# A change to a kernel

A Trainium2 kernel in raw Bass. Each change is traced through the code before it is run; then its result is given, and at the end why.

## The inputs

From the reference program:

~~~python
kernel_name = 'mk_adaln_d1_jaxref_r4_0fc955'
~~~

The reference program's inputs, by name, type and shape:

~~~text
L0_attn_x: float32 [2, 2048, 256]
L0_attn_ln_w: float32 [256]
L0_attn_ln_b: float32 [256]
L0_attn_f_W_in: float32 [1024, 256]
L0_attn_f_W_conv: float32 [512, 4]
L0_attn_f_b_conv: float32 [512]
L0_attn_f_W_x: float32 [48, 512]
L0_attn_f_W_dt: float32 [512, 16]
L0_attn_f_b_dt: float32 [512]
L0_attn_f_A_log: float32 [512, 16]
L0_attn_f_D: float32 [512]
L0_attn_f_W_out: float32 [256, 512]
L0_attn_b_W_in: float32 [1024, 256]
L0_attn_b_W_conv: float32 [512, 4]
L0_attn_b_b_conv: float32 [512]
L0_attn_b_W_x: float32 [48, 512]
L0_attn_b_W_dt: float32 [512, 16]
L0_attn_b_b_dt: float32 [512]
L0_attn_b_A_log: float32 [512, 16]
L0_attn_b_D: float32 [512]
L0_attn_b_W_out: float32 [256, 512]
L0_ffn_gate_w: float32 [8, 256]
L0_ffn_w1: float32 [8, 256, 256]
L0_ffn_b1: float32 [8, 256]
L0_ffn_w2: float32 [8, 256, 256]
L0_ffn_b2: float32 [8, 256]
L0_ffn_w3: float32 [8, 256, 256]
L0_ffn_b3: float32 [8, 256]
L0_ffn_sw1: float32 [512, 256]
L0_ffn_sw2: float32 [512, 256]
L0_ffn_sw3: float32 [256, 512]
L0_c: float32 [2, 256]
L0_wmod: float32 [256, 1536]
~~~

## The kernel

This version passes the check below. Parts that the changes do not touch are left out, as marked.

~~~python
from contextlib import ExitStack
import concourse.bass as bass
from concourse import mybir
ALU = mybir.AluOpType
ACT = mybir.ActivationFunctionType
AX_X = mybir.AxisListType.X
F32 = mybir.dt.float32
BF16 = mybir.dt.bfloat16
P = 128
BATCH, SEQ, DM = 2, 2048, 256
DI = 2 * DM
DS = 16
DR = DM // 16
TAPS = 4
HALO = TAPS - 1
TB = 512
NBLK = BATCH * SEQ // TB
SEG = SEQ // TB
NT = TB // P
KD = DM // P
NC = DI // P
GN = 4
NG = DS // GN
UNITS = NC * NG
STEPS = 2 * NBLK
NE = 8
BIG = 3.4e38
EPS = 1e-5
ROWS = 2 * DS
G_USES = (
    [("weight", e) for e in range(4)] + [("T", 0), ("weight", 4), ("weight", 5), ("gate", 0), ("weight", 6), ("weight", 7)],
    [("mask", e) for e in range(4)] + [("T", 1)] + [("mask", e) for e in (4, 5, 6, 7)] + [("wmT", 1)])
G_FIRST = ([("T", 0), ("gate", 0)], [("T", 1), ("wmT", 1)])
H_USES = 2 * NE + NC
Y_USES = 2 * NE
ROUTE = 10
STEP_USES = (
    [("out", 0, 0), ("out", 1, 1), ("xp", 0, 0), ("xp", 1, 1), ("xp", 2, 0), ("xp", 3, 1)]
    + [("z", c, c % 2) for c in range(NC)]
    + [("xdbl", 0, 0), ("dt", 0, 1), ("dt", 1, 0), ("dt", 2, 1), ("dt", 3, 0)])
XP_AT = [(5, 0), (5, 2), (7, 1), (8, 0)]
DT_AT = [(12, 0), (12, 2), (13, 0), (13, 2)]
FIRST_USES = [u for u in STEP_USES if u[0] in ("xp", "xdbl", "dt")]
def uses_of_step(step):
    if step == -1:
        return FIRST_USES
    if step == STEPS:
        return [u for u in STEP_USES if u[0] == "out"]
    own = [u for u in STEP_USES if u[0] in ("out", "z")]
    uses = own if step == STEPS - 1 else STEP_USES
    return [u for u in uses if u[0] != "out"] if step == 0 else uses
def bank_use(step, kind, index):
    bank = [u[2] for u in STEP_USES if u[:2] == (kind, index)][0]
    of_bank = lambda uses: [u[:2] for u in uses if u[2] == bank]
    if isinstance(step, int):
        return bank, (sum(len(of_bank(uses_of_step(k))) for k in range(-1, step))
                      + of_bank(uses_of_step(step)).index((kind, index)))
    mine = of_bank(STEP_USES)
    return bank, len(of_bank(FIRST_USES)) - 1 + len(mine) * step + mine.index((kind, index))
def mixer_and_experts(nc, A, out):
    with ExitStack() as top:
        sem = lambda name: top.enter_context(nc.semaphore(name))
        dram = lambda name, shape: nc.dram_tensor(name, shape, F32, kind="Internal").ap()
# ... lines 64 to 67 left out
        psum = top.enter_context(nc.psum_tensor("psum", [P, 8, TB], F32))
        keep = lambda name, shape, dt=F32: top.enter_context(nc.sbuf_tensor(name, shape, dt))
# ... lines 70 to 73 left out
        sb2 = lambda name, shape, dt=F32: mix.enter_context(nc.sbuf_tensor(name, shape, dt))
# ... lines 75 to 80 left out
        b_conv = sb2("b_conv", [P, 2, NC])
        b_dt = sb2("b_dt", [P, 2, NC])
        d_skip = sb2("d_skip", [P, 2, NC])
        limits = sb2("limits", [P, NBLK, 2])
        pre = ExitStack()
        sb1 = lambda name, shape, dt=F32: pre.enter_context(nc.sbuf_tensor(name, shape, dt))
# ... lines 87 to 94 left out
        X = sb1("X", [P, NBLK * NT, DM])
        H = sb1("H", [P, NBLK * NT, DM])
        stats = sb1("stats", [P, NBLK * NT, 6])
        mv = sb1("mv", [P, 2, NBLK * NT, 2])
        var_eps = sb1("var_eps", [P, 2, NBLK * NT])
        rstd = sb1("rstd", [P, 2, NBLK * NT])
        minus_half = sb1("minus_half", [P, SEG * NT])
        xnT_out = sb1("xnT_out", [P, 2, KD, TB])
        pre.close()
        xnT = sb2("xnT", [P, 2, KD, TB])
        xc = sb2("xc", [P, 2, NC, TB])
        dt = sb2("dt", [P, 2, NC, TB])
        sp_tmp = sb2("sp_tmp", [P, 2, TB])
        t_blk = sp_tmp[:, :, :].rearrange("p a b -> p (a b)")
        xp = sb2("xp", [P, 2, TB + HALO])
        halo = sb2("halo", [P, 2, NC, HALO])
        limit_now = sb2("limit_now", [P, 2, 2])
        sz = sb2("sz", [P, NC, TB])
        b_wide = sb2("b_wide", [P, 2, DS, TB])
        dbu = sb2("dbu", [P, 2, GN, TB])
        hst = sb2("hst", [P, 4, GN, TB])
        state = sb2("state", [P, 2, UNITS * GN])
        x_dbl = sb2("x_dbl", [48, TB])
        mix.close()
        PS_A, PS_U, PS_Y, PS_P = 0, 4, 5, 6
        ffn = ExitStack()
        sb3 = lambda name, shape, dt_=F32: ffn.enter_context(nc.sbuf_tensor(name, shape, dt_))
# ... lines 122 to 190 left out
        bank_free = [sem("bank_free0"), sem("bank_free1")]
        xp_head = sem("xp_head")
        xp_body = sem("xp_body")
        halo_saved = sem("halo_saved")
        conv_step = sem("conv_step")
        conv_done = sem("conv_done")
        xc_done = sem("xc_done")
        bc_stored = sem("bc_stored")
        rows_loaded = [[sem(f"rows_loaded{k}{g}") for g in range(NG)] for k in range(2)]
        sp_step = sem("sp_step")
        sp_done = sem("sp_done")
        dt_done = sem("dt_done")
        dtu_done = sem("dtu_done")
        exp_done = sem("exp_done")
        mult_done = sem("mult_done")
        scan_done = sem("scan_done")
        limit_set = sem("limit_set")
        prod_done = sem("prod_done")
        state_saved = sem("state_saved")
# ... lines 210 to 252 left out
        def meet(eng, n):
            eng.drain().then_inc(phase, 1)
            eng.wait_ge(phase, 5 * n)
        def time_order(ap, backward):
            return ap[:, ::-1] if backward else ap
        def wait_apart(eng):
            eng.sem_inc(waited, 1)
        def filled(eng, S, kind, index):
            bank, before = bank_use(S, kind, index)
            eng.wait_ge(bank_full[bank], before + 1)
            return PS_P + bank
        def drained(eng, S, kind, index):
            bank, before = bank_use(S, kind, index)
            eng.wait_ge(bank_free[bank], before + 1)
        def rows_ready(eng, is_c, g, q):
            eng.wait_ge(rows_loaded[is_c][g], 16 * (q + 1))
        def take_bank(pe, S, kind, index):
            bank, before = bank_use(S, kind, index)
            if not (isinstance(before, int) and before == 0):
                pe.wait_ge(bank_free[bank], before)
            return bank
        def run_steps(eng, step):
            step(0, 0, 0)
            step(0, 1, 1)
            with eng.Fori(1, NBLK - 1) as i:
                step(i, 0, 2 * i)
                step(i, 1, 2 * i + 1)
            step(NBLK - 1, 0, STEPS - 2)
            step(NBLK - 1, 1, STEPS - 1)
        def is_first(q):
            return isinstance(q, int) and q == 0
        def is_last(q):
            return isinstance(q, int) and q == STEPS - 1
        def run_blocks(eng, body):
            body(0, 0)
            body(1, 1)
            with eng.Fori(1, NBLK // 2 - 1) as k:
                for half in range(2):
                    body(half, 2 * k + half)
            body(0, NBLK - 2)
            body(1, NBLK - 1)
        def g_count(i, kind, index, bank):
            if isinstance(i, int) and i == -1:
                return G_FIRST[bank].index((kind, index))
            uses = G_USES[bank]
            if isinstance(i, int) and i == NBLK - 1:
                uses = [u for u in uses if u not in G_FIRST[bank]]
            return len(G_FIRST[bank]) + len(G_USES[bank]) * i + uses.index((kind, index))
        def g_bank(kind, index):
            return {"T": index, "gate": 0, "weight": 0, "mask": 1, "wmT": 1}[kind]
        def g_filled(eng, i, kind, index):
            bank = g_bank(kind, index)
            eng.wait_ge(g_full[bank], g_count(i, kind, index, bank) + 1)
        def g_drained(eng, i, kind, index):
            bank = g_bank(kind, index)
            eng.wait_ge(g_free[bank], g_count(i, kind, index, bank) + 1)
        def g_take(pe, i, kind, index):
            bank = g_bank(kind, index)
            before = g_count(i, kind, index, bank)
            if not (isinstance(before, int) and before == 0):
                pe.wait_ge(g_free[bank], before)
        @block.sync
        def _(sp):
# ... lines 316 to 344 left out
            def block_of(i, D):
                if D == 0:
                    return i
                return (i // SEG) * SEG + (SEG - 1 - i % SEG)
            def load_xnT(i, D):
                wait_apart(sp)
                sp.dma_start(xnT[:, D].rearrange("p k t -> p (k t)"),
                             xnT_dram[bass.ds(block_of(i, D), 1)].rearrange("k p n -> (k p) n")
                             ).then_inc(xnT_loaded[D], 16)
            def store_rows(q, D):
                drained(sp, q - 1, "xdbl", 0)
                sp.dma_start(bc_dram[D].rearrange("a (r t) -> (a r) t", r=ROWS), x_dbl[0:ROWS, :]
                             ).then_inc(bc_stored, 16)
            def spread_rows(is_c, g, q, D):
                if g == 0 and not is_c:
                    sp.wait_ge(bc_stored, 16 * (q + 1))
                    wait_apart(sp)
                if not is_first(q):
                    sp.wait_ge(prod_done if is_c else mult_done, UNITS * (q - 1) + UNITS - NG + g + 1)
                at = (DS * is_c + GN * g) * TB
                sp.dma_start(b_wide[:, is_c, g * GN:(g + 1) * GN, :].rearrange("p n t -> p (n t)"),
                             bc_dram[D, :, at:at + GN * TB].broadcast_to((P, GN * TB))
                             ).then_inc(rows_loaded[is_c][g], 16)
            def spread_first_rows(q, D):
                store_rows(q, D)
                for is_c, g in ((0, 0), (0, 1), (0, 2), (1, 0), (0, 3), (1, 1)):
                    spread_rows(is_c, g, q, D)
            def load_sum(i, D, q):
                if not is_first(q):
                    sp.wait_ge(t_stored, 16 * q)
                    wait_apart(sp)
                sp.wait_ge(dt_done, NC * (q + (1 if is_last(q) else 2)))
                wait_apart(sp)
                sp.dma_start(t_blk, t_dram[bass.ds(block_of(i, D), 1)].rearrange("k p n -> (k p) n")
                             ).then_inc(t_loaded, 16)
            def store_sum(i, D, q):
                drained(sp, q + 1, "out", 1)
                wait_apart(sp)
                sp.dma_start(t_dram[bass.ds(block_of(i, D), 1)].rearrange("k p n -> (k p) n"), t_blk
                             ).then_inc(t_stored, 16)
            load_xnT(0, 0)
            load_xnT(0, 1)
            spread_first_rows(0, 0)
            def step(i, D, q):
                before = (i if D else i - 1, 1 - D, q - 1)
                if not is_first(q):
                    load_sum(*before)
                for g in (2, 3):
                    spread_rows(1, g, q, D)
                if not is_first(q):
                    store_sum(*before)
                if not (isinstance(q, int) and q + 2 >= STEPS):
                    filled(sp, q, "z", 3)
                    load_xnT(i + 1, D)
                if not is_last(q):
                    spread_first_rows(q + 1, 1 - D)
            run_steps(sp, step)
            load_sum(NBLK - 1, 1, STEPS - 1)
            store_sum(NBLK - 1, 1, STEPS - 1)
            sp.wait_ge(t_stored, 16 * STEPS)
            meet(sp, 2)
            for dst, name in ((gate, "gate"), (fmod, None)):
                sp.dma_start(dst[:], mod_dram if name is None else A[name]).then_inc(f_gate_loaded, 16)
            def load_block(i):
                wait_apart(sp)
                sp.dma_start(xin[:].rearrange("p t d -> p (t d)"),
                             A["x"][bass.ds(i, 1)].rearrange("k p n -> (k p) n")).then_inc(f_in, 16)
                sp.dma_start(tin[:].rearrange("p t d -> p (t d)"),
                             t_dram[bass.ds(i, 1)].rearrange("k p n -> (k p) n")).then_inc(f_in, 16)
# ... lines 414 to 417 left out
            def store_block(i, half):
                sp.wait_ge(f_o, i + 1)
                wait_apart(sp)
                sp.dma_start(out[bass.ds(i, 1)].rearrange("k p n -> (k p) n"),
                             o_blk[:, half].rearrange("p t d -> p (t d)")).then_inc(f_out[half], 16)
# ... lines 423 to 434 left out
        def _(pool):
            nc.gpsimd.memset(ident[:], 0.0).then_inc(consts, 1)
            nc.gpsimd.memset(row_pick32[:], 0.0).then_inc(consts, 1)
            nc.gpsimd.memset(minus_half[:], -0.5).then_inc(consts, 1)
            pool.wait_ge(consts, 3)
            nc.gpsimd.affine_select(out=ident[:], in_=ident[:], compare_op=ALU.not_equal, fill=1.0,
                                    base=0, pattern=[[-1, P]], channel_multiplier=1).then_inc(consts, 1)
            for part in range(3):
                nc.gpsimd.affine_select(out=row_pick32[:], in_=row_pick32[:], compare_op=ALU.not_equal,
                                        fill=1.0, base=-32 * part, pattern=[[-1, 32]],
                                        channel_multiplier=1).then_inc(consts, 1)
                pool.wait_ge(consts, 5 + part)
            nc.gpsimd.tensor_copy(row_pick[:], row_pick32[:]).then_inc(consts, 1)
            for k in range(NBLK):
                bound = 0.0 if k % SEG == SEG - 1 else BIG
                nc.gpsimd.memset(limits[:, k, 0:1], bound).then_inc(consts, 1)
                nc.gpsimd.memset(limits[:, k, 1:2], -bound).then_inc(consts, 1)
            pool.wait_ge(consts, 8 + 2 * NBLK)
            span = SEG * NT
            for ln in range(2):
                for b in range(BATCH):
                    n = ln * BATCH + b
                    pool.wait_ge(p1_var, n + 1)
                    nc.gpsimd.tensor_tensor(rstd[:, ln, b * span:(b + 1) * span],
                                            var_eps[:, ln, b * span:(b + 1) * span], minus_half[:],
                                            ALU.pow).then_inc(p1_rstd, 1)
                if ln == 0:
                    for b in range(BATCH):
                        with pool.Fori(0, SEG) as s:
                            pool.wait_ge(p1_scaled, s + (b * SEG + 1))
                            Hb = H[:, bass.ds(s * NT + b * span, NT), :]
                            nc.gpsimd.tensor_tensor(Hb, Hb, mod[:, b, 0:1, :].broadcast_to((P, NT, DM)),
                                                    ALU.add).then_inc(h_done, 1)
            meet(pool, 1)
            nc.gpsimd.memset(state[:], 0.0).then_inc(zeroed, 1)
            nc.gpsimd.memset(halo[:], 0.0).then_inc(zeroed, 1)
            def set_limit(i, D):
                nc.gpsimd.tensor_copy(limit_now[:, D:D + 1, :], limits[:, bass.ds(i, 1), :]).then_inc(limit_set, 1)
            def clamp(dst, src, D, signal):
                nc.gpsimd.tensor_scalar(dst, src, limit_now[:, D, 0:1], limit_now[:, D, 1:2],
                                        ALU.min, ALU.max).then_inc(signal, 1)
            def save_halo(c, D, q):
                pool.wait_ge(limit_set, q + 1)
                drained(pool, q - 1, "xp", c)
                wait_apart(pool)
                edge = slice(TB, TB + HALO) if D == 0 else slice(0, HALO)
                clamp(halo[:, D, c, :], xp[:, c % 2, edge], D, halo_saved)
            def add_dt(c, D, q):
                pool.wait_ge(sp_done, NC * q + c + 1)
                nc.gpsimd.tensor_tensor(dt[:, D, c, :], dt[:, D, c, :], sp_tmp[:, c % 2, :],
                                        ALU.add).then_inc(dt_done, 1)
            def unit(u, D, q):
                g = u % NG
                U = UNITS * q + u
                last = TB - 1 if D == 0 else 0
                h = hst[:, u % 4, :, :]
                pool.wait_ge(scan_done, GN * U + GN)
                wait_apart(pool)
                clamp(state[:, D, u * GN:(u + 1) * GN].rearrange("p (a b) -> p a b", b=1),
                      h[:, :, last:last + 1], D, state_saved)
                rows_ready(pool, 1, g, q)
                pool.wait_ge(state_saved, U + 1)
                nc.gpsimd.tensor_tensor(h, h, b_wide[:, 1, g * GN:(g + 1) * GN, :],
                                        ALU.mult).then_inc(prod_done, 1)
            set_limit(0, 0)
            pool.wait_ge(zeroed, 2)
            for c in range(NC):
                save_halo(c, 0, 0)
            for c in range(NC):
                add_dt(c, 0, 0)
            def step(i, D, q):
                for t in range(UNITS):
                    ahead = not is_last(q)
                    if ahead and t == 2:
                        set_limit(i + D, 1 - D)
                    if ahead and t in (6, 7, 8, 9):
                        save_halo(t - 6, 1 - D, q + 1)
                    if ahead and t in (13, 14):
                        add_dt(2 * (t - 13), 1 - D, q + 1)
                    if t > 0:
                        unit(t - 1, D, q)
                    elif not is_first(q):
                        unit(UNITS - 1, 1 - D, q - 1)
                    if ahead and t in (13, 14):
                        add_dt(2 * (t - 13) + 1, 1 - D, q + 1)
            run_steps(pool, step)
            unit(UNITS - 1, 1, STEPS - 1)
            meet(pool, 2)
            nc.gpsimd.memset(minus_half3[:], -0.5).then_inc(f_const, 1)
            nc.gpsimd.memset(lower[:], 1.0).then_inc(f_const, 1)
            pool.wait_ge(f_const, 2)
            nc.gpsimd.affine_select(out=lower[:], in_=lower[:], compare_op=ALU.is_gt, fill=0.0, base=0,
                                    pattern=[[1, NE], [-1, NE]], channel_multiplier=0).then_inc(f_const, 1)
            pool.wait_ge(f_gate_loaded, 32)
            def mod_row(n, j):
                return fmod[:, bass.ds(n // SEG, 1), j:j + 1, :].rearrange(
                    "p a b d -> p (a b) d").broadcast_to((P, NT, DM))
            def norm_power(n):
                pool.wait_ge(f_var, n + 1)
                nc.gpsimd.tensor_tensor(frstd[:], fvar[:], minus_half3[:], ALU.pow).then_inc(f_rstd, 1)
            def norm_shift(n):
                pool.wait_ge(f_scaled, n + 1)
                nc.gpsimd.tensor_tensor(h2[:], h2[:], mod_row(n, 1), ALU.add).then_inc(f_h2, 1)
            def add_expert(e, half, i):
                pool.wait_ge(f_prod, 2 * NE * i + 2 * e + 2)
                if e > 1:
                    pool.wait_ge(f_y, (NE - 1) * i + e - 1)
                nc.gpsimd.tensor_tensor(y[:, half], y[:, half], prod[:, e % 2], ALU.add).then_inc(f_y, 1)
            def add_residual(half, i):
                pool.wait_ge(f_o_mul, 2 * i + 2)
                nc.gpsimd.tensor_tensor(o_blk[:, half], o_blk[:, half], x1[:, half], ALU.add).then_inc(f_o, 1)
            def body(half, i):
                ahead = not (isinstance(i, int) and i == NBLK - 1)
                for e in range(1, NE):
                    if ahead and e == 1:
                        norm_power(i + 1)
                    add_expert(e, half, i)
                    if ahead and e == 2:
                        norm_shift(i + 1)
                add_residual(half, i)
# ... lines 555 to 558 left out
        def _(act):
# ... lines 560 to 569 left out
            act.wait_ge(w_loaded, 16 * 9)
            nc.scalar.activation(neg_a[:], neg_a[:], ACT.Exp).then_inc(neg_a_done, 1)
            def copy_xnT(k):
                for half in range(2):
                    for kd in range(KD):
                        act.wait_ge(xnT_full, k * 4 + 2 * half + kd + 1)
                        if not isinstance(k, int):
                            act.wait_ge(xnT_stored[half], 16 * k)
                        nc.scalar.activation(xnT_out[:, half, kd, :], psum[:, 2 * half + kd, :], ACT.Identity,
                                             scale=ln_w[:, kd:kd + 1], bias=ln_b[:, kd:kd + 1]
                                             ).then_inc(xnT_copied, 1)
# ... lines 581 to 584 left out
            def copy_xp(c, D, q):
# ... lines 586 to 588 left out
                if c == 0 and not (isinstance(q, int) and q < 2):
                    filled(act, q - 1, "out", 1)
                edge = slice(0, HALO) if D == 0 else slice(TB, TB + HALO)
                body_ = slice(HALO, HALO + TB) if D == 0 else slice(0, TB)
                nc.scalar.activation(xp[:, c % 2, edge], halo[:, D, c, :], ACT.Copy).then_inc(xp_head, 1)
                bank = filled(act, q - 1, "xp", c)
                nc.scalar.activation(xp[:, c % 2, body_], psum[:, bank, :], ACT.Copy).then_inc(xp_body, 1)
                nc.scalar.activation(xc[:, D, c, :], psum[:, bank, :], ACT.Copy,
                                     scale=w_conv[:, D, c, HALO:TAPS]).then_inc(bank_free[bank - PS_P], 1)
            def silu_z(c, q):
                if not is_first(q):
                    act.wait_ge(yg_done, NC * q)
                bank = filled(act, q, "z", c)
                nc.scalar.activation(sz[:, c, :], psum[:, bank, :], ACT.Silu).then_inc(bank_free[bank - PS_P], 1)
            def silu_xc(c, D, q):
                act.wait_ge(conv_done, NC * q + c + 1)
                nc.scalar.activation(xc[:, D, c, :], xc[:, D, c, :], ACT.Silu,
                                     bias=b_conv[:, D, c:c + 1]).then_inc(xc_done, 1)
            def copy_x_dbl(q):
                if not is_first(q):
                    act.wait_ge(bc_stored, 16 * q)
                bank = filled(act, q - 1, "xdbl", 0)
                nc.scalar.activation(x_dbl[:], psum[0:48, bank, :], ACT.Copy).then_inc(bank_free[bank - PS_P], 1)
            def softplus(c, D, q):
                if not (isinstance(q, int) and q == 0 and c < 2):
                    act.wait_ge(dt_done, NC * q + c - 1)
                if isinstance(q, int) and q < 2:
                    pass
                else:
                    act.wait_ge(t_stored, 16 * (q - 1))
                bank = filled(act, q - 1, "dt", c)
                tmp = sp_tmp[:, c % 2, :]
                nc.scalar.activation(dt[:, D, c, :], psum[:, bank, :], ACT.Relu,
                                     bias=b_dt[:, D, c:c + 1]).then_inc(sp_step, 1)
                nc.scalar.activation(tmp, psum[:, bank, :], ACT.Abs,
                                     bias=b_dt[:, D, c:c + 1]).then_inc(bank_free[bank - PS_P], 1)
                drained(act, q - 1, "dt", c)
                nc.scalar.activation(tmp, tmp, ACT.Exp, scale=-1.0).then_inc(sp_step, 1)
                act.wait_ge(sp_step, 2 * (NC * q + c) + 2)
                nc.scalar.activation(tmp, tmp, ACT.Ln, bias=1.0).then_inc(sp_done, 1)
            def decay(u, n, D, q):
                c, g = divmod(u, NG)
                K = GN * (UNITS * q + u) + n
                if g == 0 and n == 0:
                    act.wait_ge(dt_done, NC * q + c + 1)
                if not (isinstance(K, int) and K < GN):
                    act.wait_ge(scan_done, K - GN + 1)
                nc.scalar.activation(psum[:, PS_A + n, :], dt[:, D, c, :], ACT.Exp,
                                     scale=neg_a[:, D, c, g * GN + n:g * GN + n + 1]).then_inc(exp_done, 1)
            act.wait_ge(zeroed, 2)
            for c in range(NC):
                copy_xp(c, 0, 0)
            for c in range(NC):
                silu_xc(c, 0, 0)
            copy_x_dbl(0)
            for c in range(NC):
                softplus(c, 0, 0)
            def step(i, D, q):
                for t in range(UNITS):
                    for n in range(GN):
                        if (t, n) == (10, 1):
                            silu_z(0, q)
                            silu_z(1, q)
                            if not is_last(q):
                                for c in range(NC):
                                    silu_xc(c, 1 - D, q + 1)
                            silu_z(2, q)
                            silu_z(3, q)
                        decay(t, n, D, q)
                        if is_last(q):
                            continue
                        if (t, n) in XP_AT:
                            copy_xp(XP_AT.index((t, n)), 1 - D, q + 1)
                        if (t, n) == (11, 1):
                            copy_x_dbl(q + 1)
                        if (t, n) in DT_AT:
                            softplus(DT_AT.index((t, n)), 1 - D, q + 1)
            run_steps(act, step)
            meet(act, 2)
            def h2_transposed(n, half):
                for kd in range(KD):
                    g_filled(act, n - 1, "T", kd)
                    nc.scalar.activation(h2T[:, half, kd, :], psum[:, kd, :], ACT.Copy).then_inc(g_free[kd], 1)
            def exp_scores(n):
                g_drained(act, n - 1, "gate", 0)
                nc.scalar.activation(score[:], score[:], ACT.Exp).then_inc(f_exp, 1)
            def route_hi(n, half):
                g_filled(act, n - 1, "wmT", 1)
                nc.scalar.activation(wm3[0:16, half, :], psum[0:16, 1, :], ACT.Copy).then_inc(f_whi, 1)
            def route_mid(n, half):
                g_drained(act, n - 1, "wmT", 1)
                nc.scalar.activation(wm_mid[:], wm_r[:], ACT.Copy).then_inc(f_wmid, 1)
                nc.scalar.activation(wm3[32:48, half, :], wm_r[:], ACT.Copy).then_inc(f_wmid, 1)
            def mask_row(e, i):
                if not (isinstance(i, int) and i == 0 and e < 2):
                    act.wait_ge(f_m3, 2 * (NE * i + e - 2) + 2)
                g_filled(act, i, "mask", e)
                nc.scalar.activation(mask_wide[:, e % 2, :], psum[:, 1, :], ACT.Copy).then_inc(g_free[1], 1)
            def silu_h1(e, i):
                for hc in range(2):
                    act.wait_ge(f_h1_full, H_USES * i + 2 * e + hc + 1)
                    if not (isinstance(i, int) and i == 0 and e < 2):
                        act.wait_ge(f_x2_full, Y_USES * i + 2 * e - 2)
                    nc.scalar.activation(h1[:, e % 2, hc, :], psum[:, 2 + hc, :], ACT.Silu,
                                         bias=b1[:, e, hc:hc + 1]).then_inc(f_h1, 1)
            def silu_shared(c, i):
                act.wait_ge(f_h1_full, H_USES * i + 2 * NE + c + 1)
                if not (isinstance(i, int) and i == 0 and c < 2):
                    act.wait_ge(f_sh_u, NC * i + c - 1)
                nc.scalar.activation(g_silu[:, c % 2, :], psum[:, 2 + c % 2, :], ACT.Silu).then_inc(f_h1, 1)
# ... lines 699 to 723 left out
        def _(dve):
# ... lines 725 to 741 left out
            def normalise(dst, src, ln, tile):
                nc.vector.tensor_scalar(dst[:, bass.ds(tile, 1), :].rearrange("p a n -> p (a n)"),
                                        src[:, bass.ds(tile, 1), :].rearrange("p a n -> p (a n)"),
                                        mv[:, ln, bass.ds(tile, 1), 0:1].rearrange("p a n -> p (a n)"),
                                        rstd[:, ln, bass.ds(tile, 1)],
                                        ALU.subtract, ALU.mult).then_inc(p1_norm, 1)
# ... lines 748 to 786 left out
            def conv(c, D, q):
                S = q - 1
                drained(dve, S, "xp", c)
                src = xp[:, c % 2, :]
                dst = xc[:, D, c, :]
                for j in range(HALO):
                    at = j if D == 0 else HALO - j
                    if j > 0:
                        dve.wait_ge(conv_step, (HALO - 1) * (NC * q + c) + j)
                    nc.vector.scalar_tensor_tensor(dst, src[:, at:at + TB], w_conv[:, D, c, j:j + 1], dst,
                                                   ALU.mult, ALU.add
                                                   ).then_inc(conv_step if j < HALO - 1 else conv_done, 1)
            def add_skip(c, D, q):
                dve.wait_ge(unit_summed, UNITS * q + NG * (c + 1))
                nc.vector.scalar_tensor_tensor(xc[:, D, c, :], xc[:, D, c, :], d_skip[:, D, c:c + 1],
                                               psum[:, PS_Y, :], ALU.mult, ALU.add).then_inc(y_skip, 1)
            def gate_y(c, D, q):
                dve.wait_ge(y_skip, NC * q + c + 1)
                drained(dve, q, "z", c)
                nc.vector.tensor_tensor(xc[:, D, c, :], xc[:, D, c, :], sz[:, c, :], ALU.mult
                                        ).then_inc(yg_done, 1)
            def add_out(S):
                dve.wait_ge(t_loaded, 16 * S)
                for b in range(2):
                    bank = filled(dve, S, "out", b)
                    dst = t_blk[:, b * TB:(b + 1) * TB]
                    nc.vector.tensor_tensor(dst, dst, psum[:, bank, :], ALU.add
                                            ).then_inc(bank_free[bank - PS_P], 1)
            def multiply(u, D, q):
                c, g = divmod(u, NG)
                U = UNITS * q + u
                if g == 0:
                    dve.wait_ge(dt_done, NC * q + c + 1)
                    dve.wait_ge(xc_done, NC * q + c + 1)
                    if not (isinstance(U, int) and U == 0):
                        dve.wait_ge(mult_done, U)
                    nc.vector.tensor_tensor(psum[:, PS_U, :], dt[:, D, c, :], xc[:, D, c, :], ALU.mult
                                            ).then_inc(dtu_done, 1)
                    dve.wait_ge(dtu_done, NC * q + c + 1)
                rows_ready(dve, 0, g, q)
                if not (isinstance(U, int) and U < 2):
                    dve.wait_ge(scan_done, GN * (U - 1))
                nc.vector.tensor_tensor(dbu[:, u % 2, :, :],
                                        psum[:, PS_U:PS_U + 1, :].broadcast_to((P, GN, TB)),
                                        b_wide[:, 0, g * GN:(g + 1) * GN, :], ALU.mult).then_inc(mult_done, 1)
            def scans(u, D, q):
                U = UNITS * q + u
                dve.wait_ge(mult_done, U + 1)
                if not (isinstance(U, int) and U < 4):
                    dve.wait_ge(unit_summed, U - 3)
                for n in range(GN):
                    dve.wait_ge(exp_done, GN * U + n + 1)
                    nc.vector.tensor_tensor_scan(
                        time_order(hst[:, u % 4, n, :], D), time_order(psum[:, PS_A + n, :], D),
                        time_order(dbu[:, u % 2, n, :], D), state[:, D, u * GN + n:u * GN + n + 1],
                        ALU.mult, ALU.add).then_inc(scan_done, 1)
# ... lines 843 to 846 left out
            def step(i, D, q):
                for t in range(UNITS):
                    if t == 2 and not is_first(q):
                        add_skip(3, 1 - D, q - 1)
                        gate_y(3, 1 - D, q - 1)
                    if t == 4 and not is_first(q):
                        add_out(q)
                    if t in (6, 10, 14):
                        add_skip((t - 6) // 4, D, q)
                    if t in (11, 12, 15):
                        gate_y({11: 0, 12: 1, 15: 2}[t], D, q)
                    if t + 1 < UNITS:
                        multiply(t + 1, D, q)
                    elif not is_last(q):
                        multiply(0, 1 - D, q + 1)
                    scans(t, D, q)
                    if is_last(q):
                        continue
                    if 5 <= t < 9:
                        conv(t - 5, 1 - D, q + 1)
            run_steps(dve, step)
            add_skip(3, 1, STEPS - 1)
            gate_y(3, 1, STEPS - 1)
            add_out(STEPS)
            meet(dve, 2)
            nc.vector.memset(wm3[:], 0.0).then_inc(wm3_zeroed, 1)
            dve.wait_ge(f_gate_loaded, 32)
            def mod_row(n, j):
                return fmod[:, bass.ds(n // SEG, 1), j:j + 1, :].rearrange(
                    "p a b d -> p (a b) d").broadcast_to((P, NT, DM))
# ... lines 877 to 892 left out
            def norm_apply(n, half):
                dve.wait_ge(f_rstd, n + 1)
                if not (isinstance(n, int) and n == 0):
                    for kd in range(KD):
                        g_filled(dve, n - 2, "T", kd)
                for tt in range(NT):
                    nc.vector.tensor_scalar(h2[:, tt, :], x1[:, half, tt, :], fmv[:, tt, 0:1], frstd[:, tt:tt + 1],
                                            ALU.subtract, ALU.mult).then_inc(f_norm, 1)
                dve.wait_ge(f_norm, NT * (n + 1))
                nc.vector.tensor_tensor(h2[:], h2[:], mod_row(n, 2), ALU.mult).then_inc(f_scaled, 1)
            def shift_logits(n):
                g_filled(dve, n - 1, "gate", 0)
                logits = psum[:, 0, 0:NT * NE].rearrange("p (t e) -> p t e", t=NT)
                nc.vector.tensor_reduce(fmax[:], logits, axis=AX_X, op=ALU.max).then_inc(f_route, 1)
                dve.wait_ge(f_route, ROUTE * n + 1)
                nc.vector.tensor_tensor(score[:], logits,
                                        fmax[:].rearrange("p (t a) -> p t a", a=1).broadcast_to((P, NT, NE)),
                                        ALU.subtract).then_inc(g_free[0], 1)
            def top_two(n):
                count = [ROUTE * n + 1]
                def chain(ins):
                    ins.then_inc(f_route, 1)
                    count[0] = count[0] + 1
                    dve.wait_ge(f_route, count[0])
# ... lines 917 to 933 left out
            def route_r1(n, half):
                dve.wait_ge(f_whi, n + 1)
                g_filled(dve, n - 1, "wmT", 1)
                nc.vector.tensor_tensor(wm_r[:], psum[0:16, 1, :], wm3[0:16, half, :], ALU.subtract
                                        ).then_inc(g_free[1], 1)
            def route_lo(n, half):
                dve.wait_ge(f_wmid, 2 * n + 2)
                nc.vector.tensor_tensor(wm3[64:80, half, :], wm_r[:], wm_mid[:], ALU.subtract).then_inc(f_wlo, 1)
            def scale_in(e, half, i):
                g_filled(dve, i, "weight", e)
                if not (isinstance(i, int) and i == 0 and e < 2):
                    dve.wait_ge(f_x3_full, H_USES * i + 2 * e - (2 if e > 1 else 2 + NC))
                nc.vector.tensor_tensor(xs[:, e % 2], h2T[:, half], psum[:, 0:1, :].broadcast_to((P, KD, TB)),
                                        ALU.mult).then_inc(g_free[0], 1)
            def gate_x3(e, half, i):
                g_drained(dve, i, "mask", e)
                for c in range(KD):
                    dve.wait_ge(f_x3_full, H_USES * i + 2 * e + c + 1)
                    nc.vector.scalar_tensor_tensor(m3[:, e % 2, c, :], psum[:, 4 + c, :], b3[:, e, c:c + 1],
                                                   mask_wide[:, e % 2, :], ALU.add, ALU.mult).then_inc(f_m3, 1)
# ... lines 954 to 966 left out
            def shared(c, i):
                dve.wait_ge(f_h1, H_USES * i + 2 * NE + c + 1)
                dve.wait_ge(f_x3_full, H_USES * i + 2 * NE + c + 1)
                if not (isinstance(i, int) and i == 0):
                    dve.wait_ge(f_o_full, 2 * i)
                nc.vector.tensor_tensor(u_sh[:, c, :], g_silu[:, c % 2, :], psum[:, 4 + c % 2, :], ALU.mult
                                        ).then_inc(f_sh_u, 1)
            def scale_out(half, i, k):
                for b in range(2):
                    dve.wait_ge(f_o_full, 2 * i + b + 1)
                    if k is not None:
                        dve.wait_ge(f_out[half], 16 * k)
                    row = fmod[:, bass.ds(i // SEG, 1), 3:4, :].rearrange(
                        "p a b d -> p (a b) d").broadcast_to((P, 2, DM))
                    nc.vector.tensor_tensor(o_blk[:, half, 2 * b:2 * b + 2, :],
                                            psum[:, 6 + b, :].rearrange("p (t d) -> p t d", t=2), row,
                                            ALU.mult).then_inc(f_o_mul, 1)
# ... lines 984 to 1016 left out
        def _(pe):
# ... lines 1018 to 1026 left out
            def transpose_xn(k):
                for half in range(2):
                    pe.wait_ge(p1_norm, NBLK * NT + k * 2 * NT + half * NT + NT)
                    if k > 0:
                        pe.wait_ge(xnT_copied, k * 4 + 2 * half - 2)
                    for kd in range(KD):
                        for tt in range(NT):
                            ins = nc.tensor.transpose(
                                psum[:, 2 * half + kd, tt * P:(tt + 1) * P],
                                X[:, (2 * k + half) * NT + tt, kd * P:(kd + 1) * P], ident[:])
                        ins.then_inc(xnT_full, 1)
# ... lines 1038 to 1040 left out
            def project_x(c, D, q):
                if c == 0:
                    n = q // 2 + 1 if isinstance(q, int) else (q - D) // 2 + 1
                    pe.wait_ge(xnT_loaded[D], 16 * n)
                bank = take_bank(pe, q - 1, "xp", c)
                for k in range(KD):
                    ins = nc.tensor.matmul(psum[:, PS_P + bank, :], w_in[:, D, k, c * P:(c + 1) * P],
                                           xnT[:, D, k, :], start=(k == 0), stop=(k == KD - 1))
                ins.then_inc(bank_full[bank], 1)
            def project_z(c, D, q):
                bank = take_bank(pe, q, "z", c)
                for k in range(KD):
                    ins = nc.tensor.matmul(psum[:, PS_P + bank, :], w_in[:, D, k, DI + c * P:DI + (c + 1) * P],
                                           xnT[:, D, k, :], start=(k == 0), stop=(k == KD - 1))
                ins.then_inc(bank_full[bank], 1)
            def project_out(D, S):
                pe.wait_ge(yg_done, NC * S)
                for b in range(2):
                    bank = take_bank(pe, S, "out", b)
                    for half in range(2):
                        tok = slice((2 * b + half) * P, (2 * b + half + 1) * P)
                        for c in range(NC):
                            ins = nc.tensor.matmul(psum[:, PS_P + bank, half * DM:(half + 1) * DM],
                                                   xc[:, D, c, tok], w_out[:, D, c, :],
                                                   start=(c == 0), stop=(c == NC - 1))
                    ins.then_inc(bank_full[bank], 1)
            def project_xdbl(D, q):
                pe.wait_ge(xc_done, NC * (q + 1))
                bank = take_bank(pe, q - 1, "xdbl", 0)
                for c in range(NC):
                    ins = nc.tensor.matmul(psum[0:48, PS_P + bank, :], w_x[:, D, c, :], xc[:, D, c, :],
                                           start=(c == 0), stop=(c == NC - 1))
                ins.then_inc(bank_full[bank], 1)
            def project_dt(c, D, q):
                drained(pe, q - 1, "xdbl", 0)
                bank = take_bank(pe, q - 1, "dt", c)
                nc.tensor.matmul(psum[:, PS_P + bank, :], w_dt[32:48, D, c * P:(c + 1) * P], x_dbl[32:48, :],
                                 start=True, stop=True).then_inc(bank_full[bank], 1)
            def sum_state(u, n, D, q):
                c, g = divmod(u, NG)
                U = UNITS * q + u
                if n == 0:
                    pe.wait_ge(prod_done, U + 1)
                    if g == 0 and not (isinstance(U, int) and U == 0):
                        pe.wait_ge(y_skip, NC * q + c)
                ins = nc.tensor.matmul(psum[:, PS_Y, :], ident[:], hst[:, u % 4, n, :],
                                       start=(g == 0 and n == 0), stop=(g == NG - 1 and n == GN - 1))
                if n == GN - 1:
                    ins.then_inc(unit_summed, 1)
            pe.wait_ge(w_out_done, 2)
            for c in range(NC):
                project_x(c, 0, 0)
            project_xdbl(0, 0)
            for c in range(NC):
                project_dt(c, 0, 0)
            def step(i, D, q):
                for t in range(UNITS):
                    for n in range(GN):
                        if t == 3 and n == 0 and not is_first(q):
                            project_out(1 - D, q)
                        if t == 8 and n in (1, 3):
                            project_z(n // 2, D, q)
                        if not is_last(q):
                            if t in (4, 6) and n in (1, 3):
                                project_x(t - 4 + n // 2, 1 - D, q + 1)
                            if (t, n) == (10, 2):
                                project_xdbl(1 - D, q + 1)
                            if t in (11, 12) and n in (1, 3):
                                project_dt(2 * (t - 11) + n // 2, 1 - D, q + 1)
                        if t >= 2:
                            sum_state(t - 2, n, D, q)
                        elif not is_first(q):
                            sum_state(UNITS + t - 2, n, 1 - D, q - 1)
                    if t == 9:
                        project_z(2, D, q)
                        project_z(3, D, q)
            run_steps(pe, step)
            for u in (UNITS - 2, UNITS - 1):
                for n in range(GN):
                    sum_state(u, n, 1, STEPS - 1)
            project_out(1, STEPS)
            meet(pe, 2)
            def transpose_h2(n):
                pe.wait_ge(f_h2, n + 1)
                for kd in range(KD):
                    g_take(pe, n - 1, "T", kd)
                    for tt in range(NT):
                        ins = nc.tensor.transpose(psum[:, kd, tt * P:(tt + 1) * P],
                                                  h2[:, tt, kd * P:(kd + 1) * P], ident[:])
                    ins.then_inc(g_full[kd], 1)
            def router(n, half):
                for kd in range(KD):
                    g_drained(pe, n - 1, "T", kd)
                g_take(pe, n - 1, "gate", 0)
                for tt in range(NT):
                    for kd in range(KD):
                        ins = nc.tensor.matmul(psum[:, 0, tt * NE:(tt + 1) * NE],
                                               h2T[:, half, kd, tt * P:(tt + 1) * P], gate[:, kd, :],
                                               start=(kd == 0), stop=(kd == KD - 1))
                ins.then_inc(g_full[0], 1)
            def transpose_wm(n):
                pe.wait_ge(f_wm, n + 1)
                g_take(pe, n - 1, "wmT", 1)
                for tt in range(NT):
                    ins = nc.tensor.transpose(psum[0:16, 1, tt * P:(tt + 1) * P], wm[:, tt, :], ident[:])
                ins.then_inc(g_full[1], 1)
            def spread_weight(e, half, i):
                if e == 0:
                    pe.wait_ge(f_wlo, i + 1)
                for bank, kind in ((0, "weight"), (1, "mask")):
                    g_take(pe, i, kind, e)
                    m = NE * bank + e
                    nc.tensor.matmul(psum[:, bank, :], row_pick[:, m:m + 1].broadcast_to((96, P)),
                                     wm3[:, half, :], start=True, stop=True).then_inc(g_full[bank], 1)
            def matrix(dst, w, c, src):
                for k in range(KD):
                    ins = nc.tensor.matmul(dst, w[:, k, c * P:(c + 1) * P], src[:, k, :],
                                           start=(k == 0), stop=(k == KD - 1))
                return ins
# ... lines 1160 to 1218 left out
def on_partitions(w):
    return w.reshape(w.shape[0] // P, P, *w.shape[1:]).swapaxes(0, 1)
# ... lines 1221 to 1249 left out
def kernel(**inputs):
# ... lines 1251 to 1255 left out
    aps = {name: nc.dram_tensor(f"in_{name}", v.shape, mybir.dt.from_np(v.dtype), kind="ExternalInput").ap()
           for name, v in arrays.items()}
    out = nc.dram_tensor("out_x", (NBLK, P, NT * DM), F32, kind="ExternalOutput").ap()
# ... lines 1259 to 1263 left out
~~~

## The check

Each version is built for the chip and then run in the instruction-level simulator with its race detector on. The run must end, and the outputs must be finite and agree with the reference within bounds. A version can fail by a data race, a semaphore race, a deadlock, NaN or inf, wrong values, a read of memory that it has not written, or a refusal by the build. The simulator fills memory that was never written with NaN and refuses most reads of bytes that still belong to an earlier tile.

## Change 1, to the kernel above

~~~diff
--- before.py
+++ after.py
@@ -104,8 +104,8 @@
         xnT = sb2("xnT", [P, 2, KD, TB])
         xc = sb2("xc", [P, 2, NC, TB])
         dt = sb2("dt", [P, 2, NC, TB])
-        sp_tmp = sb2("sp_tmp", [P, 2, TB])
-        t_blk = sp_tmp[:, :, :].rearrange("p a b -> p (a b)")
+        sp_tmp = sb2("sp_tmp", [P, NC, TB])
+        t_blk = sp_tmp[:, 0:2, :].rearrange("p a b -> p (a b)")
         xp = sb2("xp", [P, 2, TB + HALO])
         halo = sb2("halo", [P, 2, NC, HALO])
         limit_now = sb2("limit_now", [P, 2, 2])
@@ -197,7 +197,8 @@
         xc_done = sem("xc_done")
         bc_stored = sem("bc_stored")
         rows_loaded = [[sem(f"rows_loaded{k}{g}") for g in range(NG)] for k in range(2)]
-        sp_step = sem("sp_step")
+        sp_relu = sem("sp_relu")
+        sp_exp = sem("sp_exp")
         sp_done = sem("sp_done")
         dt_done = sem("dt_done")
         dtu_done = sem("dtu_done")
@@ -373,7 +374,7 @@
                 if not is_first(q):
                     sp.wait_ge(t_stored, 16 * q)
                     wait_apart(sp)
-                sp.wait_ge(dt_done, NC * (q + (1 if is_last(q) else 2)))
+                sp.wait_ge(dt_done, NC * (q + 1) + (0 if is_last(q) else 2))
                 wait_apart(sp)
                 sp.dma_start(t_blk, t_dram[bass.ds(block_of(i, D), 1)].rearrange("k p n -> (k p) n")
                              ).then_inc(t_loaded, 16)
@@ -480,8 +481,8 @@
                 edge = slice(TB, TB + HALO) if D == 0 else slice(0, HALO)
                 clamp(halo[:, D, c, :], xp[:, c % 2, edge], D, halo_saved)
             def add_dt(c, D, q):
-                pool.wait_ge(sp_done, NC * q + c + 1)
-                nc.gpsimd.tensor_tensor(dt[:, D, c, :], dt[:, D, c, :], sp_tmp[:, c % 2, :],
+                pool.wait_ge(sp_done, q + 1)
+                nc.gpsimd.tensor_tensor(dt[:, D, c, :], dt[:, D, c, :], sp_tmp[:, c, :],
                                         ALU.add).then_inc(dt_done, 1)
             def unit(u, D, q):
                 g = u % NG
@@ -509,14 +510,14 @@
                         set_limit(i + D, 1 - D)
                     if ahead and t in (6, 7, 8, 9):
                         save_halo(t - 6, 1 - D, q + 1)
-                    if ahead and t in (13, 14):
-                        add_dt(2 * (t - 13), 1 - D, q + 1)
+                    if t in (0, 1) and not is_first(q):
+                        add_dt(2 + t, D, q)
                     if t > 0:
                         unit(t - 1, D, q)
                     elif not is_first(q):
                         unit(UNITS - 1, 1 - D, q - 1)
-                    if ahead and t in (13, 14):
-                        add_dt(2 * (t - 13) + 1, 1 - D, q + 1)
+                    if ahead and t in (14, 15):
+                        add_dt(t - 14, 1 - D, q + 1)
             run_steps(pool, step)
             unit(UNITS - 1, 1, STEPS - 1)
             meet(pool, 2)
@@ -610,22 +611,20 @@
                 bank = filled(act, q - 1, "xdbl", 0)
                 nc.scalar.activation(x_dbl[:], psum[0:48, bank, :], ACT.Copy).then_inc(bank_free[bank - PS_P], 1)
             def softplus(c, D, q):
-                if not (isinstance(q, int) and q == 0 and c < 2):
-                    act.wait_ge(dt_done, NC * q + c - 1)
-                if isinstance(q, int) and q < 2:
-                    pass
-                else:
+                if c == 0 and not is_first(q):
+                    act.wait_ge(dt_done, NC * q)
+                if c == 0 and not (isinstance(q, int) and q < 2):
                     act.wait_ge(t_stored, 16 * (q - 1))
                 bank = filled(act, q - 1, "dt", c)
-                tmp = sp_tmp[:, c % 2, :]
                 nc.scalar.activation(dt[:, D, c, :], psum[:, bank, :], ACT.Relu,
-                                     bias=b_dt[:, D, c:c + 1]).then_inc(sp_step, 1)
-                nc.scalar.activation(tmp, psum[:, bank, :], ACT.Abs,
+                                     bias=b_dt[:, D, c:c + 1]).then_inc(sp_relu, 1)
+                nc.scalar.activation(sp_tmp[:, c, :], psum[:, bank, :], ACT.Abs,
                                      bias=b_dt[:, D, c:c + 1]).then_inc(bank_free[bank - PS_P], 1)
                 drained(act, q - 1, "dt", c)
-                nc.scalar.activation(tmp, tmp, ACT.Exp, scale=-1.0).then_inc(sp_step, 1)
-                act.wait_ge(sp_step, 2 * (NC * q + c) + 2)
-                nc.scalar.activation(tmp, tmp, ACT.Ln, bias=1.0).then_inc(sp_done, 1)
+                nc.scalar.activation(sp_tmp[:, c, :], sp_tmp[:, c, :], ACT.Exp, scale=-1.0).then_inc(sp_exp, 1)
+            def softplus_log(q):
+                act.wait_ge(sp_exp, NC * (q + 1))
+                nc.scalar.activation(sp_tmp[:], sp_tmp[:], ACT.Ln, bias=1.0).then_inc(sp_done, 1)
             def decay(u, n, D, q):
                 c, g = divmod(u, NG)
                 K = GN * (UNITS * q + u) + n
@@ -643,6 +642,7 @@
             copy_x_dbl(0)
             for c in range(NC):
                 softplus(c, 0, 0)
+            softplus_log(0)
             def step(i, D, q):
                 for t in range(UNITS):
                     for n in range(GN):
@@ -652,6 +652,7 @@
                             if not is_last(q):
                                 for c in range(NC):
                                     silu_xc(c, 1 - D, q + 1)
+                        if (t, n) == (11, 2):
                             silu_z(2, q)
                             silu_z(3, q)
                         decay(t, n, D, q)
@@ -663,6 +664,8 @@
                             copy_x_dbl(q + 1)
                         if (t, n) in DT_AT:
                             softplus(DT_AT.index((t, n)), 1 - D, q + 1)
+                        if (t, n) == (13, 3):
+                            softplus_log(q + 1)
             run_steps(act, step)
             meet(act, 2)
             def h2_transposed(n, half):
~~~

### Trace

1. The diff, hunk by hunk.
 - `sp_tmp` grows from [P,2,TB] to [P,NC,TB]; `t_blk` becomes a view of `sp_tmp[:, 0:2, :]`.
 - `sp_step` is split into `sp_relu` and `sp_exp`.
 - SP `load_sum`: the `dt_done` threshold changes from NC*(q+2) to NC*(q+1)+2, and stays NC*(q+1) for the last.
 - Pool `add_dt`: waits `sp_done` >= q+1 and reads `sp_tmp[:, c, :]`.
 - Pool `step`: `add_dt` 0 and 1 for q+1 move to t=14, 15; 2 and 3 run at t=0, 1 of the next step.
 - ACT `softplus`: waits only at c == 0, has one slot per c, and loses its Ln; the new `softplus_log(q)` waits `sp_exp` and does one Ln over all of `sp_tmp`.
 - ACT prologue: `softplus_log(0)` is added.
 - ACT `step`: `silu_z(2)`, `silu_z(3)` move from (10,1) to (11,2), touching PSUM banks PS_P+0 and PS_P+1 and `bank_free`.
 - ACT `step`: `softplus_log(q+1)` is added at (13,3).

2. Space. Printed `sb2` tensors from `xnT` on, per partition: xnT 8192, xc 16384, dt 16384, sp_tmp 8192, xp 4120, halo 96, limit_now 16, sz 8192, b_wide 65536, dbu 16384, hst 32768, state 512, x_dbl 2048, which is 178824 bytes. Weights, whose declarations are left out, sized from their indexing at fp32: w_in 16384, w_out 8192, w_x 1536, w_dt 4096, neg_a 512, w_conv 128; with the printed biases and limits, 160, that is 31008. With ident and the row picks (about 700) the total is near 210.5 KB, against about 212,800 bytes (the Trainium skill's SBUF page gives about 208 KiB as usable on trn2). No overflow follows from visible lines, though the left-out declarations keep this an estimate.

3. Prologue at q=0. Does the new log order correctly? Four Exps bring `sp_exp` to 4; `act.wait_ge(sp_exp, NC * (q + 1))` asks for 4; the Ln reads four slots all written by Abs then Exp. Each Exp follows `drained(act, q - 1, "dt", c)`, which covers its Abs. `sp_done` becomes 1, and Pool `add_dt(c,0,0)` waits for 1. Closed.

4. Is the Relu write to `dt` ordered before Pool's read, now that nothing printed waits on `sp_relu`? The Relu sits ahead of the Ln on ScalarE, whose queue the Trainium skill's PSUM page calls strict FIFO. The Exp wait is met by an instruction behind the Relu. This is ordering by in-order completion, the same dependence that lets `bank_free` cover the earlier xp copy in `copy_xp`. No unordered pair is shown, though FIFO issue alone is the weaker ground here.

5. Slot reuse. `softplus(0,·,1)` waits `dt_done` >= 4, all four prologue adds. In a middle step q+1=6, it waits 24, which includes the adds at t=0, 1 of step 5; these precede Pool's later units. `t_stored` >= 16*5 is also waited before slots 0 and 1 are rewritten. For `load_sum(.., q-1)` the threshold is NC*q+2: chunks 0 and 1 of step q added, so `t_blk` is free, and the single Ln has passed. Slots 2 and 3 lie outside `t_blk`. The last load uses 4*16=64, all adds. Closed.

6. `add_dt` positions. DVE `multiply(8)` and ACT `decay(8)` need chunk 2 (`dt_done` NC*q+3), provided by Pool at t=0 of step q. DVE `multiply(0)` for q+1 is issued at t=15 and waits NC*(q+1)+1, given by Pool at t=14 after `sp_done` q+2 from ACT at (13,3). Pool before t=14 needs scans only through unit 12. No cycle here.

7. The moved `silu_z(2)`, `silu_z(3)`. Bank 0 in `STEP_USES` order: out0, xp0, xp2, z0, z2, xdbl, dt1, dt3. Bank 1: out1, xp1, xp3, z1, z3, dt0, dt2. Does a later use of bank 0 reach ACT before z2 is freed?
 - Prologue uses of bank 0: xp0, xp2, xdbl, dt1, dt3, so 5 frees.
 - Step 0 drops the outs: xp0 (before 5), xp2 (6), z0 (7), z2 (8), xdbl (9).
 - PE at the end of t=9 does `project_z(2)`, taking at `bank_free[0]` >= 8. That value arrives with ACT's `silu_z(0)` at (10,1): 5 + xp0 + xp2 + z0 = 8.
 - PE at (10,2) does `project_xdbl(1 - D, q + 1)`, whose `take_bank` executes `pe.wait_ge(bank_free[bank], before)` with before = 9. The ninth increment is `silu_z(2, 0)`.

8. ACT in step 0. At (11,1) it issues `decay(11,1)`, then `copy_x_dbl(q + 1)`, which waits through `filled(act, q - 1, "xdbl", 0)` for `bank_full[0]` >= 10. The tenth fill is the `project_xdbl` of step 7. `silu_z(2, q)` sits at (11,2), the next n, behind this wait on the same queue.

9. Could another increment supply the ninth free? Later bank 0 frees are the xdbl copy itself, the dt1 and dt3 Abs, and out0 by `add_out`, which begins in step 1. All need fills behind the blocked `project_xdbl`. None is available.

10. Does ACT get that far? `decay(11,1)` has K=45 and waits `scan_done` >= 42, inside unit 10. `scans(10)` needs `unit_summed` >= 7; PE at t=9 has summed unit 7, giving 8. `multiply(11)` precedes it and needs 36 scans. `add_skip(1)` at t=10 needs 8. `silu_xc` needs the convs of t=5..8. All are met, so ACT arrives at `copy_x_dbl(1)` and stays, while PE stays at its `bank_free[0]` >= 9. DVE then stops once it needs `unit_summed` beyond the 8 that PE gave or exps past 46, and Pool stops with the scans.

11. Weighing. `copy_xp` is partly left out, but its printed bank frees are complete. The cycle PE (needs z2 freed) → ACT (`silu_z(2)` behind `copy_x_dbl`) → PE (`project_xdbl`) occurs in the very first step on every schedule, with no data error certain before it. The unused `sp_relu` and the space estimate are lesser risks. The forecast is a deadlock in step 0.

Verdict before the run: it deadlocks (chance of passing: 2 in 100).

### Result

The version deadlocked.

~~~text
DeadlockException: Deadlock detected!
simulate(): machine quiescent with 42 timeline(s) still parked — deadlock:
  core 0 I-148: parked on SemWait { wait: SyncWait { sync_type: semaphore, id: 131, ant_name: Some("bank_free0"), wait_mode: sem_ge_imm, wait_value: Some(10), wait_reg: None }, receive_overhead_ns: 0 }
  core 0 I-2074: parked on SemWait { wait: SyncWait { sync_type: semaphore, id: 129, ant_name: Some("bank_full0"), wait_mode: sem_ge_imm, wait_value: Some(10), wait_reg: None }, receive_overhead_ns: 8 }
  core 0 I-5403: parked on SemWait { wait: SyncWait { sync_type: semaphore, id: 153, ant_name: Some("exp_done"), wait_mode: sem_ge_imm, wait_value: Some(47), wait_reg: None }, receive_overhead_ns: 7 }
[cut]
~~~

## Trying a fix

Steps 7 and 8 found this. `bank_full0` >= 10 is `copy_x_dbl(1)`; `bank_free0` >= 10 is a drain of the same `xdbl` use; `exp_done` >= 47 is unit 11, n=2. The `(11, 2)` guard must precede the `(11, 1)` copy; this also frees bank 1 for `dt` 0.

~~~diff
--- before.py
+++ after.py
@@ -653,5 +653,5 @@
                                 for c in range(NC):
                                     silu_xc(c, 1 - D, q + 1)
-                        if (t, n) == (11, 2):
+                        if (t, n) == (11, 1):
                             silu_z(2, q)
                             silu_z(3, q)
~~~

At (11, 1) both silus run before `decay` and `copy_x_dbl`, so `bank_free0` reaches 9 and `project_xdbl` can fill. ScalarE gets there with `scan_done` >= 41, which needs only `unit_summed` 8, already given at t=9. The dt additions and `t_blk` thresholds also close on recount. The main remaining risk is a hidden race: Pool's read of `dt` relies on the Relu completing before the counted Exp, as other printed copies do. Chance of passing: 87 in 100.

The patched version passed the check.

The pass confirms that the cycle is gone and that nothing behind it fails the check; the patched version was not run on a chip. The patch cures the fault, giving up one `n` of the delay of `silu_z`. Moving the `copy_x_dbl` guard to `(11, 2)` is another place, untried. The forecast's "needs only `unit_summed` 8" is false: `scans(10)` also waits `mult_done` >= 11 and `exp_done` >= 41.

## Why change 1 failed

The deciding rule comes from the code: a queue stopped at a wait cannot issue the later increment that would release it. In the passing kernel `silu_z(2, q)` at `(10, 1)` preceded the copy, so its free never lay behind a wait that depended on it. A chip would hang too, since the semaphores and program order are the same (not run).

The trace in hindsight. The forecast was right, by the real cause; steps 7 to 9 decided it. One number is false. Step 10 says `multiply(11)` "needs 36 scans"; `GN * (U - 1)` gives 4*10 = 40. Those are complete after `scans(9)`, so its conclusion stands. Step 1's "waits only at c == 0" holds for `dt_done` and `t_stored` alone: `filled` and `drained` still wait at every `c`. Step 2 rested on left-out declarations; the run reaching the simulator settles that the version was built. Step 4's doubt was about `sp_relu`, which nothing printed waits on. The patched version keeps those lines and passed with the race detector on, so the check accepts that order.

To carry over. When an instruction that increments a semaphore is moved later on its engine's queue, check that no wait now ahead of it depends, directly or through other queues, on that increment. For a drain of a shared PSUM bank, list the bank's uses in counted order to find the fills that wait for it.
